# A change to a kernel

A Trainium2 kernel in raw Bass. Each change is traced through the code before it is run; then its result is given, and at the end why.

## The inputs

From the reference program:

~~~python
kernel_name = 'mk_lm_tower_d1_tok_ids1024_r4_e20548'
~~~

The reference program's inputs, by name, type and shape:

~~~text
x: int32 [128, 128]
L0_tok_freq_real_w: float32 [50257, 32]
L0_tok_freq_imag_w: float32 [50257, 32]
L0_tok_mode_weights: float32 [32]
L0_tok_phase_offset: float32 [32]
L0_tok_fte_w: float32 [64, 256]
L0_tok_fte_b: float32 [256]
L0_tok_pos_phases: float32 [1024, 256]
L0_tok_afno_wr: float32 [8, 32, 32, 32]
L0_tok_afno_wi: float32 [8, 32, 32, 32]
L0_tok_ln1_g: float32 [256]
L0_tok_ln1_b: float32 [256]
L0_tok_mlp_w1: float32 [256, 1024]
L0_tok_mlp_b1: float32 [1024]
L0_tok_mlp_w2: float32 [1024, 256]
L0_tok_mlp_b2: float32 [256]
L0_tok_ln2_g: float32 [256]
L0_tok_ln2_b: float32 [256]
L0_attn_Wqkv: float32 [256, 768]
L0_attn_Wproj: float32 [256, 256]
L0_ffn_w_gate: float32 [704, 256]
L0_ffn_w_up: float32 [704, 256]
L0_ffn_w_down: float32 [256, 704]
~~~

## The kernel

This version passes the check below. Parts that the changes do not touch are left out, as marked.

~~~python
from contextlib import ExitStack
import math
import numpy as np
import concourse.bass as bass
from concourse import mybir
F32 = mybir.dt.float32
F32R = mybir.dt.float32r
BF16 = mybir.dt.bfloat16
I32 = mybir.dt.int32
ALU = mybir.AluOpType
ACT = mybir.ActivationFunctionType
AX = mybir.AxisListType
P = 128
# ... lines 14 to 16 left out
N_HEAD = 16
# ... lines 18 to 21 left out
SEQS = 4
HP = 64
def after(eng, sem, value):
    if not isinstance(value, int) or value > 0:
        eng.wait_ge(sem, value)
def hold(eng, passed):
    eng.sem_inc(passed, 1)
def run_steps(eng, count, stages, lag_max, unroll=2):
    turns = count + lag_max
    head = -(-(lag_max + 3) // unroll) * unroll
    tail = head + (count - head) // unroll * unroll
    def turn(t, static):
        for lag, fn in stages:
            if isinstance(t, int) and not 0 <= t - lag < count:
                continue
            fn(t - lag, (static - lag) % unroll)
    for t in range(min(head, turns)):
        turn(t, t)
    if tail > head:
        with eng.Fori(head // unroll, tail // unroll) as r:
            for u in range(unroll):
                turn(r * unroll + u, head + u)
    for t in range(max(tail, head), turns):
        turn(t, t)
def tower(nc, a, c, out):
    B, T = a["x"].shape[1], a["x"].shape[0]
    V, FEAT = a["table"].shape
    D = a["fte_w"].shape[1]
    M = FEAT // 2
# ... lines 51 to 53 left out
    DH = D // N_HEAD
# ... lines 55 to 61 left out
    with ExitStack() as whole:
        def sb_in(stack):
            return lambda name, shape, dt=F32: stack.enter_context(nc.sbuf_tensor(name, shape, dt))
        def ps_in(stack):
            return lambda name, shape, dt=F32: stack.enter_context(nc.psum_tensor(name, shape, dt))
        def sem(name):
            return whole.enter_context(nc.semaphore(name))
        sb = sb_in(whole)
        passed_dve, passed_pe, passed_pool = sem("passed_dve"), sem("passed_pe"), sem("passed_pool")
        residual = nc.dram_tensor("residual", [B, T, D], F32, kind="Internal").ap()
        mixed = nc.dram_tensor("mixed", [B, T, D], F32, kind="Internal").ap()
        attended = nc.dram_tensor("attended", [B, T, D], F32, kind="Internal").ap()
        ident = sb("ident", [P, P])
        ident_bf = sb("ident_bf", [P, P], BF16)
        causal_neg = sb("causal_neg", [P, 4, P], BF16)
# ... lines 77 to 102 left out
        with ExitStack() as ph:
# ... lines 104 to 123 left out
            ps_t = [pb(f"ps_t{i}", [P, 512]) for i in range(4)]
# ... lines 125 to 137 left out
            def _(sp):
# ... lines 139 to 150 left out
                sp.dma_start(ident_bf[:, :], c["ident_bf"]).then_inc(loaded_tables, 16)
                sp.dma_start(causal_neg[:, :, :], c["causal_neg"]).then_inc(loaded_tables, 16)
# ... lines 153 to 159 left out
            def _(act):
# ... lines 161 to 177 left out
                nc.scalar.activation(small[:, 1:2], small[:, 0:1], ACT.Exp).then_inc(act_chain, 1)
# ... lines 179 to 205 left out
            def moves():
                for n, (dst, src, _) in enumerate(tile_jobs()):
                    yield dst, ps_t[n % 4][0:dst.shape[0], 0:dst.shape[1]]
            @block.vector
            def _(dve):
# ... lines 211 to 220 left out
                step(v.tensor_scalar(small[:, 2:3], small[:, 1:2], 1.0, None, ALU.add))
                dve.wait_ge(act_chain, 2)
                step(v.tensor_scalar(small[:, 4:5], mode_w[:, :], 0.0, None, ALU.max))
                step(v.tensor_tensor(small[:, 5:6], small[:, 4:5], small[:, 3:4], ALU.add))
# ... lines 225 to 228 left out
                def reduce_angle(phi, k, y, z):
                    step(v.tensor_scalar(k, phi, 1.0 / TWO_PI, BIG, ALU.mult, ALU.add))
                    step(v.tensor_scalar(k, k, BIG, None, ALU.subtract))
                    step(v.scalar_tensor_tensor(out=y, in0=k, scalar=-C1, in1=phi, op0=ALU.mult, op1=ALU.add))
                    step(v.scalar_tensor_tensor(out=y, in0=k, scalar=-C2, in1=y, op0=ALU.mult, op1=ALU.add))
                    step(v.scalar_tensor_tensor(out=y, in0=k, scalar=-C3, in1=y, op0=ALU.mult, op1=ALU.add))
                    step(v.tensor_scalar(y, y, PI_IN, -PI_IN, ALU.min, ALU.max))
                    step(v.tensor_scalar(z.bitcast(I32), y.bitcast(I32), SIGN_BIT, None, ALU.bitwise_or))
                    step(v.tensor_scalar(z, z, math.pi / 2, None, ALU.add))
# ... lines 238 to 247 left out
                step(v.scalar_tensor_tensor(out=w_embed[0:FEAT, 0:D], in0=feat_im[:, :], scalar=small[:, 15:16],
                                            in1=feat_re[:, :], op0=ALU.mult, op1=ALU.add))
# ... lines 250 to 252 left out
                def quantise(x2, n):
# ... lines 254 to 257 left out
                    step(v.tensor_reduce(q_max[:, 0:n], x3, AX.X, ALU.max, apply_absolute_value=True))
# ... lines 259 to 264 left out
                    step(v.tensor_tensor(y, y, p, ALU.add))
                    step(v.tensor_tensor(y, y, p, ALU.subtract))
# ... lines 267 to 276 left out
            def _(pe):
                pe.wait_ge(loaded_tables, 16 * TABLES)
                for n, (dst, src, part) in enumerate(tile_jobs()):
# ... lines 280 to 282 left out
                    nc.tensor.transpose(ps_t[n % 4][0:dst.shape[0], 0:dst.shape[1]], src,
                                        ident[0:rows, 0:rows]).then_inc(w_transposed, 1)
        spec_stack = ExitStack()
        spectrum = spec_stack.enter_context(nc.sbuf_tensor("spectrum", [P, HALVES, MC, B], F32))
        with ExitStack() as ph:
            tb, pb = sb_in(ph), ps_in(ph)
            tokens = tb("tokens", [P, B], I32)
# ... lines 290 to 306 left out
            def _(sp):
# ... lines 308 to 311 left out
                run_steps(sp, B, [(0, store)], 0)
                for s in range(2):
                    sp.wait_ge(res_stored[s], 16 * (B // 2))
            @block.gpsimd
            def _(pool):
# ... lines 317 to 326 left out
                run_steps(pool, B, [(0, gather)], 0)
            @block.scalar
            def _(act):
# ... lines 330 to 332 left out
                def evacuate_feats(i, s):
                    act.wait_ge(feats_turned, i + 1)
                    after(act, embedded, i - 1)
                    nc.scalar.copy(feats_t[s][0:FEAT, :], ps_ft[s][0:FEAT, 0:P]).then_inc(feats_t_ready, 1)
                def write_spectrum(i, s):
                    act.wait_ge(dft_done, i + 1)
                    nc.scalar.copy(spectrum[:, :, :, bass.ds(i, 1)].rearrange("p h m b -> p (h m) b"),
                                   ps_dft[s][:, 0:HALVES * MC].rearrange("p (m b) -> p m b", b=1)).then_inc(spec_written, 1)
                run_steps(act, B, [(1, evacuate_feats), (2, write_spectrum)], 2)
            @block.tensor
            def _(pe):
# ... lines 344 to 359 left out
                run_steps(pe, B, [(1, embed), (2, transform)], 2)
            @block.vector
            def _(dve):
                def rotate(i, s):
# ... lines 364 to 369 left out
                    nc.vector.tensor_tensor(emb[s][:, :], rotated[s][:, 0:D], rotated[s][:, D:2 * D], ALU.add).then_inc(emb_ready, 1)
                run_steps(dve, B, [(1, rotate)], 2)
        with ExitStack() as ph:
# ... lines 373 to 376 left out
            clipped = [tb(f"clipped{s}", [P, 2, 2, B]) for s in range(2)]
            ps_mix = [pb(f"ps_mix{s}", [P, 2, 2, B]) for s in range(4)]
            mix_zeroed, mix_loaded, mix_negated = sem("mix_zeroed"), sem("mix_loaded"), sem("mix_negated")
            mix_done, mix_clipped, mix_written = sem("mix_done"), sem("mix_clipped"), sem("mix_written")
            PAIRS = M // 2
# ... lines 382 to 386 left out
            def _(sp):
                for h in range(HALVES):
                    if h == 0:
                        sp.wait_ge(mix_zeroed, 2)
                    else:
                        sp.wait_ge(mix_done, h * PAIRS)
# ... lines 393 to 398 left out
            def _(act):
                for h in range(HALVES):
                    act.wait_ge(mix_loaded, 16 * 2 * NB4 * (h + 1))
                    if h:
                        act.wait_ge(mix_done, h * PAIRS)
                    nc.scalar.mul(w_n[:, :, :], w_i[:, :, :], -1.0).then_inc(mix_negated, 1)
            @block.tensor
            def _(pe):
                for h in range(HALVES):
                    pe.wait_ge(mix_loaded, 16 * 2 * NB4 * (h + 1))
                    pe.wait_ge(mix_negated, h + 1)
                    for q in range(PAIRS):
                        n = h * PAIRS + q
                        after(pe, mix_written, n - 3)
                        for e in range(2):
# ... lines 414 to 416 left out
                            nc.tensor.matmul(acc[:, e, :, :].rearrange("p c b -> p (c b)"), w_r[:, m, :],
                                             spectrum[:, h, 2 * m:2 * m + 2, :].rearrange("p c b -> p (c b)"),
                                             start=True, stop=False, skip_group_check=True)
                            nc.tensor.matmul(acc[:, e, 0, :], w_n[:, m, :], im, start=False, stop=False, skip_group_check=True)
                            last = nc.tensor.matmul(acc[:, e, 1, :], w_i[:, m, :], re, start=False, stop=True, skip_group_check=True)
                        last.then_inc(mix_done, 1)
            @block.vector
            def _(dve):
                nc.vector.memset(w_i[:, :, :], 0.0).then_inc(mix_zeroed, 1)
                for h in range(HALVES):
                    for q in range(PAIRS):
                        n = h * PAIRS + q
# ... lines 429 to 433 left out
                        nc.vector.tensor_tensor(spectrum[:, h, 4 * q:4 * q + 4, :].rearrange("p (e c) b -> p e c b", e=2),
                                                ps_mix[n % 4][:, :, :, :], clipped[n % 2][:, :, :, :],
                                                ALU.subtract).then_inc(mix_written, 1)
        N = B // SEQS
        with ExitStack() as ph:
# ... lines 439 to 445 left out
            stats = one("stats", [P, SEQS, 6])
# ... lines 447 to 471 left out
            LAG = 3
# ... lines 473 to 476 left out
            def _(sp):
# ... lines 478 to 483 left out
                run_steps(sp, N, [(0, load), (3, store)], LAG)
# ... lines 485 to 487 left out
            def _(pool):
# ... lines 489 to 492 left out
                def norm1(i, s):
                    pool.wait_ge(tm_mv1, i + 1)
                    nc.gpsimd.tensor_tensor(rs1[:, :], mv1[:, :, 1], eps_t[:, 0:SEQS], ALU.add).then_inc(tm_rs1, 1)
                    pool.wait_ge(tm_rs1, 2 * i + 1)
                    nc.gpsimd.tensor_tensor(rs1[:, :], rs1[:, :], neg_half[:, :], ALU.pow).then_inc(tm_rs1, 1)
                def scale1(i, s):
# ... lines 499 to 502 left out
                    nc.gpsimd.tensor_tensor(xb[s][:, :, :], y1[:, :, :], bcast_seq(ln1_b), ALU.add).then_inc(tm_xb, 1)
                def bias2(i, s):
                    pool.wait_ge(tm_xb, 2 * i + 1)
                    pool.wait_ge(tm_xt, HALVES * (i + 1))
                    nc.gpsimd.tensor_tensor(xb[s][:, :, :], xb[s][:, :, :], bcast_seq(b2), ALU.add).then_inc(tm_xb, 1)
                def norm2(i, s):
                    pool.wait_ge(tm_mv2, i + 1)
                    nc.gpsimd.tensor_tensor(rs2[:, :], mv2[:, :, 1], eps_t[:, 0:SEQS], ALU.add).then_inc(tm_rs2, 1)
                    pool.wait_ge(tm_rs2, 2 * i + 1)
                    nc.gpsimd.tensor_tensor(rs2[:, :], rs2[:, :], neg_half[:, :], ALU.pow).then_inc(tm_rs2, 1)
                def scale2(i, s):
# ... lines 514 to 517 left out
                    nc.gpsimd.tensor_tensor(h_out[s][:, :, :], y2[:, :, :], bcast_seq(ln2_b), ALU.add).then_inc(tm_out, 1)
                run_steps(pool, N, [(1, norm1), (1, scale1), (0, pick), (1, bias2), (2, norm2), (2, scale2)], LAG)
            @block.scalar
            def _(act):
                def take_modes(i, s):
                    for k in range(2):
                        act.wait_ge(tm_turned, 2 * i + k + 1)
                        after(act, tm_inv, i)
                        nc.scalar.copy(modes_t[:, k, :], ps_a[k][:, 0:HALVES * P]).then_inc(tm_modes_t, 1)
# ... lines 527 to 531 left out
                def take_x(i, s):
                    for k in range(HALVES):
                        act.wait_ge(tm_xt, HALVES * i + k + 1)
                        after(act, tm_up, HIDT * (i - 1))
                        nc.scalar.copy(x1t[s][:, k, :], ps_a[k][:, :]).then_inc(tm_x1t, 1)
                run_steps(act, N, [(1, take_modes), (2, gelu), (1, take_x)], LAG)
            @block.tensor
            def _(pe):
                def inverse(i, s):
# ... lines 541 to 548 left out
                    for k in range(2):
                        pe.wait_ge(tm_modes_t, 2 * i + k + 1)
                        for e in range(2):
                            r = slice(MC * e, MC * e + MC)
                            last = nc.tensor.matmul(ps_x[:, e, k * D:(k + 1) * D], idft[r, :], modes_t[r, k, :], start=True, stop=True)
                    last.then_inc(tm_inv, 1)
                def up(i, s):
# ... lines 556 to 562 left out
                def turn_x(i, s):
# ... lines 564 to 569 left out
                def down(i, s):
# ... lines 571 to 577 left out
                run_steps(pe, N, [(1, inverse), (2, up), (1, turn_x), (2, down)], LAG)
            @block.vector
            def _(dve):
                def norm(i, x, st, st_sem, mv, mv_sem, rs_sem, rs, y, n_sem, y_used, y_count):
# ... lines 582 to 592 left out
                    for b in range(SEQS):
                        last = nc.vector.tensor_scalar(y[:, b, :], x[:, b, :], mv[:, b, 0:1], rs[:, b:b + 1], ALU.subtract, ALU.mult)
                    last.then_inc(n_sem, 1)
                def first(i, s):
# ... lines 597 to 599 left out
                    nc.vector.tensor_tensor(x1[:, :, :].rearrange("p (k e) d -> p e k d", e=2),
                                            ps_x[:, :, :].rearrange("p e (k d) -> p e k d", k=2),
                                            res_in[s][:, :, :].rearrange("p (k e) d -> p e k d", e=2), ALU.add).then_inc(tm_x1, 1)
                    dve.wait_ge(tm_x1, i + 1)
                    norm(i, x1, stats, tm_st1, mv1, tm_mv1, tm_rs1, rs1, y1, tm_n1, tm_xb, 2 * i - 1)
                def second(i, s):
# ... lines 606 to 608 left out
                    nc.vector.tensor_tensor(x2[:, :, :].rearrange("p b d -> p (b d)"), ps_y[:, :, :].rearrange("p a n -> p (a n)"),
                                            xb[s][:, :, :].rearrange("p b d -> p (b d)"), ALU.add).then_inc(tm_x2, 1)
                    dve.wait_ge(tm_x2, i + 1)
                    norm(i, x2, stats2, tm_st2, mv2, tm_mv2, tm_rs2, rs2, y2, tm_n2, tm_out, i)
                run_steps(dve, N, [(1, first), (2, second)], LAG)
        spec_stack.close()
        with ExitStack() as ph:
# ... lines 616 to 618 left out
            QK = 2 * N_HEAD
            PAIRS = N_HEAD // 2
            MAXC = 3 * DH
# ... lines 622 to 628 left out
            v_aug = slots(4, "at_v_aug", [P, N_HEAD, DH + 1])
# ... lines 630 to 632 left out
            stack = two("at_stack", [P, QK, HP])
            neg_max = tb("at_neg_max", [P, N_HEAD])
            kt = two("at_kt", [P, PAIRS, P], F32R)
            kt_diag = two("at_kt_diag", [P, PAIRS, 2, P], F32R)
            qt = two("at_qt", [P, PAIRS, P], F32R)
            qmt_diag = tb("at_qmt_diag", [P, PAIRS, 2, P], F32R)
            probs = two("at_probs", [P, N_HEAD, P])
            inv = tb("at_inv", [P, N_HEAD])
            yv = two("at_yv", [P, D])
            yt = two("at_yt", [P, HALVES, P])
            h_new = two("at_h_new", [P, D])
            ps_s = pb("ps_s", [P, N_HEAD, P])
            ps_t = pb("ps_tr", [P, 2, 4, P])
# ... lines 646 to 652 stand in the diff
            at_turned, at_taken = sem("at_turned"), sem("at_taken")
            at_qk = sem("at_qk")
            at_rot, at_roped, at_split, at_copied = sem("at_rot"), sem("at_roped"), sem("at_split"), sem("at_copied")
            at_s, at_max, at_max_split, at_st2, at_exp, at_mask = (sem("at_s"), sem("at_max"), sem("at_max_split"),
                                                                   sem("at_st2"), sem("at_exp"), sem("at_mask"))
            at_o, at_inv, at_y, at_proj, at_new = sem("at_o"), sem("at_inv"), sem("at_y"), sem("at_proj"), sem("at_new")
            at_stored = [sem(f"at_stored{s}") for s in range(2)] * 2
            at_pads_set, at_wq_scaled = sem("at_pads_set"), sem("at_wq_scaled")
# ... lines 661 to 667 stand in the diff
                if isinstance(i, int):
                    return (jobs_before(what, i) + n) % 2
                return (s * JOBS + steady_jobs(what) + n) % 2
            def count(t, upto):
                return sum(n * sum(1 for u in range(t) if 0 <= u - lag < B)
                           + (n if ORDER.index(w) < upto and 0 <= t - lag < B else 0) for w, (lag, n) in TURN.items())
            def steady_jobs(what):
                steady = LAG + 2
                return count(steady, ORDER.index(what)) - JOBS * (steady - TURN[what][0])
            def jobs_before(what, i):
                lag = TURN[what][0]
                if isinstance(i, int) and i < 0:
                    return -JOBS
                if isinstance(i, int):
                    return count(i + lag, ORDER.index(what))
                return i * JOBS + steady_jobs(what)
# ... lines 684 to 686 left out
            def _(sp):
# ... lines 688 to 690 left out
                def load_again(i, s):
                    after(sp, at_new, i - 1)
                    sp.dma_start(h_again[s][:, :], seq(mixed, i)).then_inc(at_again[s], 16)
                def store(i, s):
                    sp.wait_ge(at_new, i + 1)
                    sp.dma_start(seq(attended, i), h_new[s][:, :]).then_inc(at_stored[s], 16)
                run_steps(sp, B, [(0, load), (5, load_again), (7, store)], LAG, unroll=4)
                for s in range(2):
                    sp.wait_ge(at_stored[s], 16 * (B // 2))
            @block.gpsimd
            def _(pool):
                for s in range(2):
                    nc.gpsimd.memset(stack[s][:, :, :], 0.0).then_inc(at_pads_set, 1)
                    pool.wait_ge(at_pads_set, 2 * s + 1)
                    nc.gpsimd.memset(stack[s][:, N_HEAD:QK, MAXC:MAXC + 2], 1.0).then_inc(at_pads_set, 1)
                for s in range(4):
                    nc.gpsimd.memset(v_aug[s][:, :, DH:DH + 1], 1.0).then_inc(at_pads_set, 1)
                for tile in (kt_diag[0], kt_diag[1], qmt_diag):
                    nc.gpsimd.memset(tile[:, :, :, :].bitcast(I32), 0).then_inc(at_pads_set, 1)
                def norm(i, s):
                    pool.wait_ge(at_mv, i + 1)
                    nc.gpsimd.tensor_tensor(rs[s][:, :], mv[s][:, 1:2], eps_t[:, 0:1], ALU.add).then_inc(at_rs, 1)
                    pool.wait_ge(at_rs, 2 * i + 1)
                    nc.gpsimd.tensor_tensor(rs[s][:, :], rs[s][:, :], neg_half[:, 0:1], ALU.pow).then_inc(at_rs, 1)
                def rope_add(i, s):
                    pool.wait_ge(at_rot, 3 * (i + 1))
                    after(pool, at_split, 3 * i)
# ... lines 718 to 729 stand in the diff
                run_steps(pool, B, [(1, norm), (2, rope_add), (4, mask)], LAG, unroll=4)
            @block.scalar
            def _(act):
                nc.scalar.mul(wqkv[:, :, 0:D], wqkv[:, :, 0:D], 1.0 / math.sqrt(DH)).then_inc(at_wq_scaled, 1)
                def take(what, n, i, s, dst, tiles):
                    act.wait_ge(at_turned, jobs_before(what, i) + n + 1)
                    nc.scalar.copy(dst, tiles(ps_t[:, bank_of(what, n, i, s), :, :])).then_inc(at_taken, 1)
                pair_of = lambda bank: bank[:, 0:2, :]
                four_of = lambda bank: bank
                def take_x(i, s):
                    after(act, at_qk, i - 1)
                    take("x", 0, i, s, xnt[s][:, :, :], pair_of)
                def take_y(i, s):
# ... lines 743 to 749 stand in the diff
                            take(what, n, i, s, dst[:, 4 * n:4 * n + 4, :], four_of)
                def take_v(i, s):
                    after(act, at_o, i - 3)
                    if isinstance(i, int) and i == 0:
# ... lines 754 to 773 stand in the diff
                    after(pe, at_taken, jobs_before(what, i) + n - 1)
                def turn(what, n, i, s, tiles):
                    bank_free(what, n, i)
                    for k, tile in enumerate(tiles):
                        last = nc.tensor.transpose(ps_t[:, bank_of(what, n, i, s), k, :], tile, ident[:, :])
                    last.then_inc(at_turned, 1)
                def pair(s, first, p):
# ... lines 781 to 786 stand in the diff
                    turn("y", 0, i, s, [yv[s][:, k * P:(k + 1) * P] for k in range(HALVES)])
# ... lines 788 to 793 stand in the diff
                    pe.wait_ge(at_taken, jobs_before("x", i) + 1)
                    after(pe, at_rot, 3 * i)
                    if isinstance(i, int) and i == 0:
                        pe.wait_ge(at_wq_scaled, 1)
                    for k in range(HALVES):
                        last = nc.tensor.matmul(ps_qk[:, :], xnt[s][:, k, :], wqkv[:, k, 0:2 * D], start=(k == 0), stop=(k == HALVES - 1))
                    last.then_inc(at_qk, 1)
                def project_out(i, s):
                    pe.wait_ge(at_taken, jobs_before("y", i) + 1)
                    for k in range(HALVES):
                        last = nc.tensor.matmul(ps_o[:, 0:D], yt[s][:, k, :], wproj[:, k, :], start=(k == 0), stop=(k == HALVES - 1))
                    last.then_inc(at_proj, 1)
# ... lines 806 to 823 stand in the diff
                    for k in range(HALVES):
# ... lines 825 to 848 stand in the diff
                    dve.wait_ge(at_in[s], (i - s % 2) * 8 + 16)
                    nc.vector.bn_stats(st[:, :], h_in[s][:, :]).then_inc(at_st, 1)
                    dve.wait_ge(at_st, i + 1)
                    hold(dve, passed_dve)
                    nc.vector.bn_aggr(mv[s][:, :], st[:, :]).then_inc(at_mv, 1)
                def normalise_x(i, s):
                    dve.wait_ge(at_mv, i + 1)
                    dve.wait_ge(at_rs, 2 * (i + 1))
                    after(dve, at_turned, jobs_before("x", i - 2) + 1)
                    nc.vector.tensor_scalar(xn[s][:, :], h_in[s][:, :], mv[s][:, 0:1], rs[s][:, 0:1], ALU.subtract, ALU.mult).then_inc(at_xn, 1)
                def rope(i, s):
# ... lines 860 to 862 left out
                    wide = lambda t: t.rearrange("p (o d) -> p o d", o=1).to_broadcast([P, QK, t.shape[1]])
                    nc.vector.tensor_tensor(r_cos[:, :, :], qk, wide(rope_cos[:, :]), ALU.mult).then_inc(at_rot, 1)
                    nc.vector.tensor_tensor(r_sin[:, :, 0:DH:2], qk[:, :, 1:DH:2], wide(rope_sin[:, 0:DH:2]), ALU.mult).then_inc(at_rot, 1)
                    nc.vector.tensor_tensor(r_sin[:, :, 1:DH:2], qk[:, :, 0:DH:2], wide(rope_sin[:, 1:DH:2]), ALU.mult).then_inc(at_rot, 1)
                def add(i, s):
                    dve.wait_ge(at_proj, i + 1)
# ... lines 869 to 887 stand in the diff
                def normalise(i, s):
                    dve.wait_ge(at_o, i + 1)
                    after(dve, at_y, i)
                    nc.vector.reciprocal(inv[:, :], outs[:, :, DH]).then_inc(at_inv, 1)
                    dve.wait_ge(at_inv, i + 1)
                    after(dve, at_turned, jobs_before("y", i - 2) + 1)
                    nc.vector.tensor_tensor(yv[s][:, :].rearrange("p (h d) -> p h d", d=DH), outs[:, :, 0:DH],
# ... lines 895 to 901 stand in the diff
                    nc.vector.tensor_tensor(stack[s][:, 0:N_HEAD, 2 * DH:3 * DH].bitcast(F32R), roped[:, 0:N_HEAD, :],
                                            high[:, 0:N_HEAD, :], ALU.subtract).then_inc(at_split, 1)
# ... lines 904 to 910 stand in the diff
            NX, NH = D // QBLOCK, FF // QBLOCK
            HALF = FF // 2
            h_in = two("ff_h_in", [P, D])
            h_again = two("ff_h_again", [P, D])
            st = tb("ff_st", [P, 6])
            mv = two("ff_mv", [P, 2])
# ... lines 917 to 947 left out
            LAG = 6
# ... lines 949 to 956 left out
            def _(sp):
# ... lines 958 to 966 left out
                run_steps(sp, B, [(0, load), (5, load_again), (6, store)], LAG)
                for s in range(2):
                    sp.wait_ge(ff_stored[s], 16 * (B // 2))
            @block.gpsimd
            def _(pool):
                def norm(i, s):
                    pool.wait_ge(ff_mv, i + 1)
                    after(pool, ff_xn, i - 1)
                    nc.gpsimd.tensor_tensor(rs[s][:, :], mv[s][:, 1:2], eps_t[:, 0:1], ALU.add).then_inc(ff_rs, 1)
                    nc.gpsimd.tensor_tensor(neg_mean[s][:, :], mv[s][:, 0:1], neg_one[:, 0:1], ALU.mult).then_inc(ff_rs, 1)
                    pool.wait_ge(ff_rs, 3 * i + 2)
                    nc.gpsimd.tensor_tensor(rs[s][:, :], rs[s][:, :], neg_half[:, 0:1], ALU.pow).then_inc(ff_rs, 1)
                def scale_x(i, s):
                    pool.wait_ge(ff_xr, i + 1)
                    after(pool, ff_xt, i - 1)
                    nc.gpsimd.tensor_tensor(blocks(xq[s]), blocks(xr[s]), per_block(xs[s], NX), ALU.mult).then_inc(ff_xq, 1)
                def scale_h(i, s):
                    pool.wait_ge(ff_hr, i + 1)
                    after(pool, ff_ht, i - 1)
                    nc.gpsimd.tensor_tensor(blocks(hq[s]), blocks(hr[s]), per_block(hsc[s], NH), ALU.mult).then_inc(ff_hq, 1)
                run_steps(pool, B, [(1, norm), (4, scale_h), (2, scale_x)], LAG)
            @block.scalar
            def _(act):
                def centre_x(i, s):
                    act.wait_ge(ff_in[s], (i - s) * 8 + 16)
                    act.wait_ge(ff_rs, 3 * (i + 1))
                    after(act, ff_xn, i)
                    nc.scalar.activation(xc[:, :], h_in[s][:, :], ACT.Identity, bias=neg_mean[s][:, 0:1]).then_inc(ff_xc, 1)
                    act.wait_ge(ff_xc, i + 1)
                    after(act, ff_xchain, 5 * (i - 2) + 4)
                    nc.scalar.activation(xn[s][:, :], xc[:, :], ACT.Copy, scale=rs[s][:, 0:1]).then_inc(ff_xn, 1)
                def take_x(i, s):
# ... lines 999 to 1001 left out
                def silu_of(i, s):
# ... lines 1003 to 1005 left out
                def above_one_h(i, s):
# ... lines 1007 to 1009 left out
                def above_one_x(i, s):
                    act.wait_ge(ff_xchain, 5 * (i + 1))
                    after(act, ff_xr, i)
                    nc.scalar.activation(xa[:, :], xp[:, :], ACT.Relu, bias=neg_round[:, 0:1], scale=ROUND).then_inc(ff_xa, 1)
                def take_h(i, s):
                    act.wait_ge(ff_ht, i + 1)
                    after(act, ff_dn, i - 1)
                    last_full = FFT_ - 1
                    nc.scalar.mul(hqt[s][:, 0:last_full, :].rearrange("p t n -> p (t n)"),
                                  ps_ht[:, :, :].rearrange("p a n -> p (a n)")[:, 0:last_full * P], -1.0)
                    nc.scalar.mul(hqt[s][0:FFL, last_full, :], ps_ht[0:FFL, last_full // 4, (last_full % 4) * P:(last_full % 4 + 1) * P],
                                  -1.0).then_inc(ff_hqt, 1)
                run_steps(act, B, [(3, take_x), (2, centre_x), (5, take_h), (3, silu_of), (4, above_one_h), (2, above_one_x)], LAG)
            @block.tensor
            def _(pe):
                def turn_x(i, s):
                    pe.wait_ge(ff_xq, i + 1)
                    after(pe, ff_xqt, i)
                    for k in range(HALVES):
                        last = nc.tensor.transpose(ps_xt[:, k * P:(k + 1) * P], xq[s][:, k * P:(k + 1) * P], ident[:, :])
                    last.then_inc(ff_xt, 1)
                def product(i, s, banks):
                    for n in banks:
# ... lines 1033 to 1036 left out
                def gate(i, s):
# ... lines 1038 to 1040 left out
                def up(i, s):
                    after(pe, ff_hid, i)
                    product(i, s, (2, 3)).then_inc(ff_up, 1)
                def turn_h(i, s):
# ... lines 1045 to 1047 left out
                        w = P if t < FFT_ - 1 else FFL
                        last = nc.tensor.transpose(ps_ht[0:w, t // 4, (t % 4) * P:(t % 4 + 1) * P], hq[s][:, t * P:t * P + w], ident[:, :])
                    last.then_inc(ff_ht, 1)
                def down(i, s):
                    pe.wait_ge(ff_hqt, i + 1)
                    after(pe, ff_new, i)
                    for t in range(FFT_):
                        w = P if t < FFT_ - 1 else FFL
                        last = nc.tensor.matmul(ps_dn[:, 0:D], hqt[s][0:w, t, :], w_dn[0:w, t, :], start=(t == 0), stop=(t == FFT_ - 1))
                    last.then_inc(ff_dn, 1)
                run_steps(pe, B, [(3, turn_x), (5, turn_h), (3, gate), (3, up), (5, down)], LAG)
            @block.vector
            def _(dve):
                v = nc.vector
                def stats(i, s):
                    dve.wait_ge(ff_in[s], (i - s) * 8 + 16)
                    after(dve, ff_rs, 3 * (i - 1))
                    v.bn_stats(st[:, :], h_in[s][:, :]).then_inc(ff_st, 1)
                    dve.wait_ge(ff_st, i + 1)
                    hold(dve, passed_dve)
                    v.bn_aggr(mv[s][:, :], st[:, :]).then_inc(ff_mv, 1)
                def x_amax(i, s):
                    dve.wait_ge(ff_xn, i + 1)
                    after(dve, ff_xchain, 5 * i)
                    v.tensor_reduce(xm[:, :], blocks(xn[s]), AX.X, ALU.max, apply_absolute_value=True).then_inc(ff_xchain, 1)
# ... lines 1073 to 1079 left out
                def x_divide(i, s):
# ... lines 1081 to 1084 left out
                def x_power(i, s):
# ... lines 1086 to 1088 left out
                def x_round_up(i, s):
                    dve.wait_ge(ff_xa, i + 1)
                    v.scalar_tensor_tensor(out=xy[:, :], in0=xa[:, :], scalar=ROUND, in1=xy[:, :], op0=ALU.add, op1=ALU.add).then_inc(ff_xup, 1)
                def x_round_down(i, s):
                    dve.wait_ge(ff_xup, i + 1)
                    after(dve, ff_xq, i - 1)
                    v.scalar_tensor_tensor(out=xr[s][:, :], in0=xa[:, :], scalar=ROUND, in1=xy[:, :], op0=ALU.add, op1=ALU.subtract).then_inc(ff_xr, 1)
# ... lines 1096 to 1101 left out
                def h_amax(i, s):
                    dve.wait_ge(ff_hid, i + 1)
                    v.tensor_reduce(hm[:, :], blocks(hid), AX.X, ALU.max, apply_absolute_value=True).then_inc(ff_hchain, 1)
# ... lines 1105 to 1111 left out
                def h_divide(i, s):
# ... lines 1113 to 1116 left out
                def h_power(i, s):
# ... lines 1118 to 1120 left out
                def h_round_up(i, s):
                    dve.wait_ge(ff_ha, i + 1)
                    v.scalar_tensor_tensor(out=hy[:, :], in0=ha[:, :], scalar=ROUND, in1=hy[:, :], op0=ALU.add, op1=ALU.add).then_inc(ff_hup, 1)
                def h_round_down(i, s):
                    dve.wait_ge(ff_hup, i + 1)
                    v.scalar_tensor_tensor(out=hr[s][:, :], in0=ha[:, :], scalar=ROUND, in1=hy[:, :], op0=ALU.add, op1=ALU.subtract).then_inc(ff_hr, 1)
                def add(i, s):
                    dve.wait_ge(ff_dn, i + 1)
                    dve.wait_ge(ff_again[s], (i - s) * 8 + 16)
                    after(dve, ff_stored[s], (i - s) * 8)
                    v.tensor_tensor(o_new[s][:, :], ps_dn[:, 0:D], h_again[s][:, :], ALU.add).then_inc(ff_new, 1)
                run_steps(dve, B, [(4, h_product), (4, h_amax), (2, x_amax), (4, h_scale), (2, x_scale), (4, h_inverse), (2, x_inverse),
                                   (4, h_divide), (2, x_divide), (4, h_power), (2, x_power), (1, stats), (6, add),
                                   (4, h_round_up), (2, x_round_up), (4, h_round_down), (2, x_round_down)], LAG)
def constants():
    T, M, DH = 128, 32, 16
    t = np.arange(T, dtype=np.float64)
    m = np.arange(M, dtype=np.float64)
    ang = 2 * np.pi * np.outer(t, m) / T
    dft = np.stack([np.cos(ang), -np.sin(ang)], axis=-1).reshape(T, 2 * M) / np.sqrt(T)
    twice = np.where(m == 0, 1.0, 2.0)[:, None]
    inv = np.stack([twice * np.cos(ang.T), -twice * np.sin(ang.T)], axis=1).reshape(2 * M, T) / np.sqrt(T)
    freq = (1.0 / np.float32(ROPE_BASE) ** (np.arange(0, DH, 2, dtype=np.float32) / np.float32(DH))).astype(np.float32)
# ... lines 1144 to 1149 left out
    return {
        "ident": np.eye(P, dtype=np.float32),
        "ident_bf": np.eye(P).astype(bf16),
        "causal_neg": np.ascontiguousarray(np.broadcast_to(neg[:, None, :], (P, 4, P))).astype(bf16),
# ... lines 1154 to 1192 left out
~~~

## The check

Each version is built for the chip and then run in the instruction-level simulator with its race detector on. The run must end, and the outputs must be finite and agree with the reference within bounds. A version can fail by a data race, a semaphore race, a deadlock, NaN or inf, wrong values, a read of memory that it has not written, or a refusal by the build. The simulator fills memory that was never written with NaN and refuses most reads of bytes that still belong to an earlier tile. The race detector takes semaphore waits and drains, with what follows from them, as order. Queue order serves between TensorE's matmuls and transposes, except in the row-tile case below; on another engine it does not order a compute instruction's write after an earlier compute instruction's read, whatever the distance. It also counts as data races, when nothing orders them, two engines on one PSUM bank and 32-partition quadrant, reads included; two matmuls from different row tiles of one tiling mode into one bank and quadrant; and two Pool instructions in which different Q7 cores both read or both write the same 16 partitions, the cores being counted from each operand's start partition. A wait on an engine's compute instruction covers its earlier compute instructions. Most reads of SBUF or PSUM bytes last written under another tensor's name are refused, padding included.

## Change 1, to the kernel above

~~~diff
--- before.py
+++ after.py
@@ -646,7 +646,7 @@
             ps_o = pb("ps_o", [P, 512])
             ps_qk = pb("ps_qk", [P, 512])
             outs = ps_o[:, 0:N_HEAD * (DH + 1)].rearrange("p (h e) -> p h e", e=DH + 1)
-            at_diag = sem("at_diag")
+            at_diag, at_qm_second = sem("at_diag"), sem("at_qm_second")
             at_in = [sem(f"at_in{s}") for s in range(2)] * 2
             at_again = [sem(f"at_again{s}") for s in range(2)] * 2
             at_st, at_mv, at_rs, at_xn = sem("at_st"), sem("at_mv"), sem("at_rs"), sem("at_xn")
@@ -661,7 +661,7 @@
             LAG = 7
             PADS = 2 * 2 + 4 + 3
             block = ph.enter_context(nc.Block())
-            TURN = {"k": (3, 2), "q": (3, 2), "v": (2, 1), "y": (6, 1), "qm": (4, 2), "x": (1, 1)}
+            TURN = {"k": (3, 2), "q": (3, 2), "y": (6, 1), "qm0": (4, 1), "v": (2, 1), "qm1": (4, 1), "x": (1, 1)}
             ORDER = list(TURN)
             JOBS = sum(n for _, n in TURN.values())
             def bank_of(what, n, i, s):
@@ -718,12 +718,12 @@
                     after(pool, at_copied, i)
                     nc.gpsimd.tensor_tensor(roped[:, :, :], r_cos[:, :, :], r_sin[:, :, :], ALU.add).then_inc(at_roped, 1)
                     pool.wait_ge(at_roped, i + 1)
-                    after(pool, at_turned, jobs_before("qm", i - 2) + 2)
+                    after(pool, at_turned, jobs_before("qm1", i - 2) + 1)
                     hold(pool, passed_pool)
                     nc.gpsimd.tensor_copy(stack[s][:, 0:N_HEAD, DH:2 * DH].bitcast(F32R), roped[:, 0:N_HEAD, :])
                     nc.gpsimd.tensor_copy(stack[s][:, N_HEAD:QK, 2 * DH:3 * DH].bitcast(F32R), roped[:, N_HEAD:QK, :]).then_inc(at_copied, 1)
                 def mask(i, s):
-                    pool.wait_ge(at_exp, i + 1)
+                    pool.wait_ge(at_exp, 2 * (i + 1))
                     hold(pool, passed_pool)
                     nc.gpsimd.affine_select(out=probs[s][:, :, :], in_=probs[s][:, :, :], compare_op=ALU.is_ge, fill=0.0,
                                             base=0, pattern=[[0, N_HEAD], [1, P]], channel_multiplier=-1).then_inc(at_mask, 1)
@@ -743,7 +743,7 @@
                     after(act, at_proj, i - 1)
                     take("y", 0, i, s, yt[s][:, :, :], pair_of)
                 def take_kq(i, s):
-                    after(act, at_st2, i - 1)
+                    after(act, at_st2, 2 * (i - 1))
                     after(act, at_diag, 2 * (i - 1))
                     for what, dst in (("k", kt[s]), ("q", qt[s])):
                         for n in range(2):
@@ -754,20 +754,22 @@
                         act.wait_ge(at_pads_set, PADS)
                     take("v", 0, i, s, v_aug[s][:, :, 0:DH],
                          lambda bank: bank[:, 0:2, :].rearrange("p k (h d) -> p (k h) d", d=DH))
-                def take_qm(i, s):
-                    after(act, at_st2, i)
-                    for n in range(2):
-                        act.wait_ge(at_turned, jobs_before("qm", i) + n + 1)
-                        for e in range(2):
-                            r = slice(HP * e, HP * (e + 1))
-                            last = nc.scalar.copy(qmt_diag[r, 4 * n:4 * n + 4, e, :], ps_t[r, bank_of("qm", n, i, s), :, :])
-                        last.then_inc(at_taken, 1)
-                def exp(i, s):
-                    act.wait_ge(at_st2, i + 1)
-                    after(act, at_o, i - 1)
-                    nc.scalar.activation(probs[s][:, :, :].rearrange("p h q -> p (h q)"),
-                                         ps_s[:, :, :].rearrange("p h q -> p (h q)"), ACT.Exp).then_inc(at_exp, 1)
-                run_steps(act, B, [(3, take_kq), (2, take_v), (6, take_y), (4, take_qm), (4, exp), (1, take_x)], LAG, unroll=4)
+                def take_qm(g):
+                    def fn(i, s):
+                        act.wait_ge(at_turned, jobs_before(f"qm{g}", i) + 1)
+                        after(act, at_st2, 2 * i - 1 + g)
+                        nc.scalar.copy(qmt_diag[0:HP, 4 * g:4 * g + 4, 0, :], ps_t[0:HP, bank_of(f"qm{g}", 0, i, s), :, :]).then_inc(at_taken, 1)
+                    return fn
+                def exp(g):
+                    def fn(i, s):
+                        act.wait_ge(at_st2, 2 * i + g + 1)
+                        after(act, at_o, i - 1)
+                        half = slice(8 * g, 8 * g + 8)
+                        nc.scalar.activation(probs[s][:, half, :].rearrange("p h q -> p (h q)"),
+                                             ps_s[:, half, :].rearrange("p h q -> p (h q)"), ACT.Exp).then_inc(at_exp, 1)
+                    return fn
+                run_steps(act, B, [(3, take_kq), (6, take_y), (4, take_qm(0)), (2, take_v), (4, take_qm(1)),
+                                   (4, exp(0)), (4, exp(1)), (1, take_x)], LAG, unroll=4)
             @block.tensor
             def _(pe):
                 def bank_free(what, n, i):
@@ -781,6 +783,7 @@
                     return stack[s][:, first + 2 * p:first + 2 * p + 2, :].rearrange("p h e -> p (h e)")
                 def turn_x(i, s):
                     pe.wait_ge(at_xn, i + 1)
+                    after(pe, at_qm_second, 2 * (i - 3) + 1)
                     turn("x", 0, i, s, [xn[s][:, k * P:(k + 1) * P] for k in range(HALVES)])
                 def turn_y(i, s):
                     pe.wait_ge(at_y, i + 1)
@@ -788,6 +791,7 @@
                 def turn_k(i, s):
                     pe.wait_ge(at_split, 3 * (i + 1))
                     pe.wait_ge(at_copied, i + 1)
+                    after(pe, at_qm_second, 2 * (i - 2) + 2)
                     for n in range(2):
                         turn("k", n, i, s, [pair(s, N_HEAD, 4 * n + k) for k in range(4)])
                 def project_qk(i, s):
@@ -806,18 +810,20 @@
                 def turn_q(i, s):
                     for n in range(2):
                         turn("q", n, i, s, [pair(s, 0, 4 * n + k) for k in range(4)])
-                def scores(i, s):
-                    after(pe, at_exp, i)
-                    for b in range(4):
-                        nc.tensor.matmul(ps_s[:, 4 * b:4 * b + 4, :].rearrange("p j q -> p (j q)"), ident_bf[:, :],
-                                         causal_neg[:, :, :].rearrange("p j q -> p (j q)"), start=True, stop=False, skip_group_check=True)
-                    pe.wait_ge(at_taken, jobs_before("q", i) + 2)
-                    pe.wait_ge(at_diag, 2 * (i + 1))
-                    for p in range(PAIRS):
-                        last = nc.tensor.matmul(ps_s[:, 2 * p:2 * p + 2, :].rearrange("p e k -> p (e k)"), qt[s][:, p, :],
-                                                kt_diag[s][:, p, :, :].rearrange("p e k -> p (e k)"),
-                                                start=False, stop=True, skip_group_check=True)
-                    last.then_inc(at_s, 1)
+                def scores(g):
+                    def fn(i, s):
+                        after(pe, at_exp, 2 * i - 1 + g)
+                        for b in (2 * g, 2 * g + 1):
+                            nc.tensor.matmul(ps_s[:, 4 * b:4 * b + 4, :].rearrange("p j q -> p (j q)"), ident_bf[:, :],
+                                             causal_neg[:, :, :].rearrange("p j q -> p (j q)"), start=True, stop=False, skip_group_check=True)
+                        pe.wait_ge(at_taken, jobs_before("q", i) + 2)
+                        pe.wait_ge(at_diag, 2 * (i + 1))
+                        for p in range(4 * g, 4 * g + 4):
+                            last = nc.tensor.matmul(ps_s[:, 2 * p:2 * p + 2, :].rearrange("p e k -> p (e k)"), qt[s][:, p, :],
+                                                    kt_diag[s][:, p, :, :].rearrange("p e k -> p (e k)"),
+                                                    start=False, stop=True, skip_group_check=True)
+                        last.then_inc(at_s, 1)
+                    return fn
                 def project_v(i, s):
                     pe.wait_ge(at_taken, jobs_before("x", i) + 1)
                     bank_free("v", 0, i)
@@ -825,24 +831,32 @@
                         last = nc.tensor.matmul(ps_t[:, bank_of("v", 0, i, s), 0:2, :].rearrange("p k n -> p (k n)"), xnt[s][:, k, :],
                                                 wqkv[:, k, 2 * D:3 * D], start=(k == 0), stop=(k == HALVES - 1))
                     last.then_inc(at_turned, 1)
-                def values(i, s):
-                    pe.wait_ge(at_mask, i + 1)
-                    after(pe, at_new, i)
-                    for h in range(N_HEAD):
-                        last = nc.tensor.matmul(outs[:, h, :], probs[s][:, h, :], v_aug[s][:, h, :], start=True, stop=True)
-                    last.then_inc(at_o, 1)
-                def turn_qm(i, s):
-                    pe.wait_ge(at_max_split, 2 * (i + 1))
-                    for n in range(2):
-                        turn("qm", n, i, s, [pair(s, 0, 4 * n + k) for k in range(4)])
-                def scores_t(i, s):
-                    pe.wait_ge(at_taken, jobs_before("qm", i) + 2)
-                    for p in range(PAIRS):
-                        last = nc.tensor.matmul(ps_s[:, 2 * p:2 * p + 2, :].rearrange("p e q -> p (e q)"), kt[s][:, p, :],
-                                                qmt_diag[:, p, :, :].rearrange("p e q -> p (e q)"), start=True, stop=True)
-                    last.then_inc(at_st2, 1)
-                run_steps(pe, B, [(4, scores), (3, turn_k), (3, turn_q), (2, project_v), (6, turn_y), (4, turn_qm),
-                                  (6, project_out), (4, scores_t), (2, project_qk), (5, values), (1, turn_x)], LAG, unroll=4)
+                def values(g):
+                    def fn(i, s):
+                        pe.wait_ge(at_mask, i + 1)
+                        after(pe, at_new, i)
+                        for h in range(8 * g, 8 * g + 8):
+                            last = nc.tensor.matmul(outs[:, h, :], probs[s][:, h, :], v_aug[s][:, h, :], start=True, stop=True)
+                        if g == 1:
+                            last.then_inc(at_o, 1)
+                    return fn
+                def turn_qm(g):
+                    def fn(i, s):
+                        pe.wait_ge(at_max_split, 4 * i + 2 * g + 2)
+                        turn(f"qm{g}", 0, i, s, [pair(s, 0, 4 * g + k) for k in range(4)])
+                    return fn
+                def scores_t(g):
+                    def fn(i, s):
+                        pe.wait_ge(at_taken, jobs_before(f"qm{g}", i) + 1)
+                        pe.wait_ge(at_qm_second, 2 * i + g + 1)
+                        for p in range(4 * g, 4 * g + 4):
+                            last = nc.tensor.matmul(ps_s[:, 2 * p:2 * p + 2, :].rearrange("p e q -> p (e q)"), kt[s][:, p, :],
+                                                    qmt_diag[:, p, :, :].rearrange("p e q -> p (e q)"), start=True, stop=True)
+                        last.then_inc(at_st2, 1)
+                    return fn
+                run_steps(pe, B, [(4, scores(0)), (4, scores(1)), (3, turn_k), (3, turn_q), (6, turn_y), (4, turn_qm(0)), (2, project_v),
+                                  (4, turn_qm(1)), (6, project_out), (4, scores_t(0)), (4, scores_t(1)), (5, values(0)),
+                                  (2, project_qk), (5, values(1)), (1, turn_x)], LAG, unroll=4)
             @block.vector
             def _(dve):
                 def stats(i, s):
@@ -869,19 +883,29 @@
                     dve.wait_ge(at_again[s], (i - s % 2) * 8 + 16)
                     after(dve, at_stored[s], (i - s % 2) * 8)
                     nc.vector.tensor_tensor(h_new[s][:, :], ps_o[:, 0:D], h_again[s][:, :], ALU.add).then_inc(at_new, 1)
-                def row_max(i, s):
-                    dve.wait_ge(at_s, i + 1)
-                    after(dve, at_max_split, 2 * i)
-                    nc.vector.tensor_reduce(neg_max[:, :], ps_s[:, :, :], AX.X, ALU.max, negate=True).then_inc(at_max, 1)
-                    dve.wait_ge(at_max, i + 1)
-                    dve.wait_ge(at_turned, jobs_before("q", i) + 2)
-                    high, low = stack[s][:, 0:N_HEAD, MAXC], stack[s][:, 0:N_HEAD, MAXC + 1]
-                    nc.vector.tensor_copy(high.bitcast(F32R), neg_max[:, :]).then_inc(at_max_split, 1)
-                    dve.wait_ge(at_max_split, 2 * i + 1)
-                    nc.vector.tensor_tensor(low.bitcast(F32R), neg_max[:, :], high, ALU.subtract).then_inc(at_max_split, 1)
+                def row_max(g):
+                    def fn(i, s):
+                        half = slice(8 * g, 8 * g + 8)
+                        dve.wait_ge(at_s, 2 * i + g + 1)
+                        after(dve, at_max_split, 4 * (i - 1) + 2 * g + 2)
+                        nc.vector.tensor_reduce(neg_max[:, half], ps_s[:, half, :], AX.X, ALU.max, negate=True).then_inc(at_max, 1)
+                        dve.wait_ge(at_max, 2 * i + g + 1)
+                        dve.wait_ge(at_turned, jobs_before("q", i) + 2)
+                        high, low = stack[s][:, half, MAXC], stack[s][:, half, MAXC + 1]
+                        nc.vector.tensor_copy(high.bitcast(F32R), neg_max[:, half]).then_inc(at_max_split, 1)
+                        dve.wait_ge(at_max_split, 4 * i + 2 * g + 1)
+                        nc.vector.tensor_tensor(low.bitcast(F32R), neg_max[:, half], high, ALU.subtract).then_inc(at_max_split, 1)
+                    return fn
+                def take_qm(g):
+                    def fn(i, s):
+                        dve.wait_ge(at_turned, jobs_before(f"qm{g}", i) + 1)
+                        after(dve, at_st2, 2 * i - 1 + g)
+                        nc.vector.tensor_copy(qmt_diag[HP:P, 4 * g:4 * g + 4, 1, :],
+                                              ps_t[HP:P, bank_of(f"qm{g}", 0, i, s), :, :]).then_inc(at_qm_second, 1)
+                    return fn
                 def diagonal(i, s):
                     dve.wait_ge(at_taken, jobs_before("k", i) + 2)
-                    after(dve, at_s, i - 1)
+                    after(dve, at_s, 2 * (i - 1))
                     for e in range(2):
                         r = slice(HP * e, HP * e + MAXC)
                         nc.vector.tensor_copy(kt_diag[s][r, :, e, :], kt[s][r, :, :]).then_inc(at_diag, 1)
@@ -895,7 +919,7 @@
                                             inv[:, :].rearrange("p (h o) -> p h o", o=1).to_broadcast([P, N_HEAD, DH]), ALU.mult).then_inc(at_y, 1)
                 def split(i, s):
                     dve.wait_ge(at_roped, i + 1)
-                    after(dve, at_turned, jobs_before("qm", i - 2) + 2)
+                    after(dve, at_turned, jobs_before("qm1", i - 2) + 1)
                     high = stack[s][:, :, 0:DH]
                     nc.vector.tensor_copy(high.bitcast(F32R), roped[:, :, :]).then_inc(at_split, 1)
                     dve.wait_ge(at_split, 3 * i + 1)
@@ -904,7 +928,8 @@
                     nc.vector.tensor_tensor(stack[s][:, N_HEAD:QK, DH:2 * DH].bitcast(F32R), roped[:, N_HEAD:QK, :],
                                             high[:, N_HEAD:QK, :], ALU.subtract).then_inc(at_split, 1)
                 dve.wait_ge(at_pads_set, PADS)
-                run_steps(dve, B, [(1, stats), (4, row_max), (3, diagonal), (1, normalise_x), (6, add), (2, rope), (5, normalise), (2, split)], LAG, unroll=4)
+                run_steps(dve, B, [(4, row_max(0)), (4, row_max(1)), (4, take_qm(0)), (4, take_qm(1)), (6, add), (3, diagonal),
+                                   (1, stats), (1, normalise_x), (2, rope), (5, normalise), (2, split)], LAG, unroll=4)
         with ExitStack() as ph:
             tb, pb = sb_in(ph), ps_in(ph)
             two = lambda name, shape, dt=F32: [tb(f"{name}{s}", shape, dt) for s in range(2)]
~~~

### Trace

1. Hunks in order.
 - `at_qm_second` is a new semaphore.
 - `TURN` splits "qm" into "qm0" and "qm1" and reorders to k, q, y, qm0, v, qm1, x.
 - Pool: the stack WAR wait becomes `jobs_before("qm1", i - 2) + 1`, and `mask` waits for `2 * (i + 1)` on `at_exp`.
 - ACT: `take_kq` counts `at_st2` in twos. `take_qm(g)` copies only partitions 0–63, and `exp(g)` works by half of `ps_s`.
 - PE: `turn_x` and `turn_k` wait on `at_qm_second`. `scores`, `values`, `turn_qm` and `scores_t` are split by half, and the run order changes.
 - DVE: `row_max(g)` works by half, and a new `take_qm(g)` copies partitions 64–127. `diagonal` and `split` get new counts, and the stage order changes.

2. Job numbering: does the PE's issue order agree with `TURN`? The PE list gives turn_k, turn_q, turn_y, turn_qm(0), project_v, turn_qm(1), turn_x for the jobs that raise `at_turned`. That is k, q, y, qm0, v, qm1, x, with lags 3, 3, 6, 4, 2, 4, 1 as in `TURN`. `JOBS` is 2+2+1+1+1+1+1 = 9. The ACT list takes kq, y, qm0, v, qm1, x, the same order. With `unroll=4`, four turns add 36 jobs, an even number, so `(s * JOBS + steady_jobs(what) + n) % 2` keeps its parity. The counts agree.

3. Score halves in `ps_s`, four banks, with g=0 on banks 0–1 and g=1 on banks 2–3. `scores(0)` at i waits `at_exp` >= 2i-1, which is exp(0) of i-1. `scores(1)` waits 2i. `scores_t(g)` overwrites after `at_taken` of qm g, whose transposes needed `at_max_split` >= 4i+2g+2, raised after the `tensor_reduce` of that half was waited for. `exp(g)` waits `at_st2` >= 2i+g+1. For i=0 the values are 1 and 2, and for i=5 they are 11 and 12. No two engines share a bank here without a wait.

4. `row_max(g)`: per i there are four increments of `at_max_split`, reaching 4i+1 to 4i+4 in DVE order. The wait 4i+2g+1 sits between the copy and the subtract of the same half, and 4(i-1)+2g+2 covers the last read of that `neg_max` half. `at_max` reaches 2i+g+1. These close.

5. `qmt_diag` is written by two engines: ACT at [0:64, e=0] and DVE at [64:128, e=1]. The bytes are disjoint, and the remaining zeros come from Pool's memset. DVE waits `PADS` before its loop; ACT waits it in `take_v` at i=0, which runs at lag 2 and so before `take_qm` at lag 4. Both wait `at_st2` >= 2i-1+g, the matching half of i-1. `scores_t(g)` waits both `at_taken` and `at_qm_second`. Both engines read the same `ps_t` bank, but partitions 0–63 and 64–127 are different quadrants, and the Trainium skill's PSUM page states that different quadrants of one bank do not collide.

6. `ps_t` bank reuse: `ps_t` is [P, 2, 4, P] fp32, so each of its two slots is one 2 KiB bank. Job m uses bank m % 2. `bank_free` waits `after(pe, at_taken, jobs_before(what, i) + n - 1)`, meaning that job m-2 was taken. Formerly ACT alone took every job. Now `at_taken` covers only the ACT half of qm0 and qm1, and DVE's read needs `at_qm_second`. Which job next writes qm0's bank?
 A middle turn numbers k 0–1, q 2–3, y 4, qm0 5, v 6, qm1 7, x 8, relative to the turn's base. So qm0 and qm1 share a parity, and qm1 is the next writer of qm0's bank. k's first job of the next turn (9) follows qm1, and x (8) follows v (6).

7. k after qm1: `after(pe, at_qm_second, 2 * (i - 2) + 2)` with k at lag 3. The qm1 of the previous turn has index t-5 = i-2, and the count is exact. The wait in `turn_x`, `2 * (i - 3) + 1`, names qm0 of the same turn, but x writes the bank of v in steady state.

8. qm1 after qm0: does a line order `turn_qm(1)` after DVE's `take_qm(0)` of the same i? `turn_qm(1)` has `pe.wait_ge(at_max_split, 4 * i + 2 * g + 2)`, that is 4i+4, then `bank_free`. The DVE list runs row_max(0), row_max(1), take_qm(0), take_qm(1), so 4i+4 is raised by row_max(1), ahead of `take_qm(0)`, and says nothing of it. `bank_free` gives ACT's half copy only. ACT's `take_qm(0)` waits `at_turned` and `at_st2`, neither of which DVE's copy feeds.

9. Could `project_v` between them carry the order? It waits `at_taken` for x and the bank of job m-2, which is y, both ACT increments. The first PE waits on `at_qm_second` in that turn that reach 2i+1 are in `scores_t(0)`, `scores_t(1)` and `turn_x`, all later in the list. None helps the earlier transposes.

10. By hand for i=0 at t=4, without y: qm0 is job 4 of the turn, v 5, qm1 6, again a gap of two. `take_qm(0)` on DVE reads `ps_t[64:128, bank]` once row_max(1) is past. PE meets `at_max_split` >= 4 at the same moment, and ACT's copy needs no row_max(1), so it may well be done. PE then writes four transposes of 128 partitions into that bank. Read and write meet in quadrants 2 and 3, unordered. The last turns drop v (from t=B+2), so qm0 and qm1 part there; the middle turns do not.

11. Remaining places. `values(0)` has no increment, but `values(1)` follows on PE and `at_o` covers both. `mask` waits `at_exp` 2(i+1), both halves. `exp` waits `at_o` >= i-1 for a two-slot `probs`. For a cycle: `take_qm(1)` on DVE needs turn_qm(1), which needs row_max(1) and ACT's takes, all earlier in their queues; `add` needs project_out, ahead of scores_t. No cycle appears. Operands are legal: DVE and ACT read PSUM and write fp32-size data.

12. Forecast: the waits on `at_qm_second` fit an order with qm0, qm1 and x adjacent, but project_v stands between the qm halves, so qm1 reuses qm0's bank while DVE may still read it. This pair is unordered on every schedule in the ordinary turns. Damaged values could follow on some timings, yet the race is met first.

Verdict before the run: it fails with a data race (chance of passing: 5 in 100).

### Result

The version failed with a data race.

~~~text
PsumBankConflict: PSUM bank conflict (core 0): PE WRITE(ps_tr) and the earlier DVE READ(ps_tr) both use PSUM bank 5, partitions 64-95, and nothing orders them: the earlier instruction is DVE instruction #1271 and engine PE is only synchronized with DVE instructions through #1270.
Prior Instruction I-6018 : DVE TensorCopy wait:S[at_turned]>=14 out=[dt.float32r@at_qmt_diag_set+131200:[[2048, 64], [256, 4], [1, 128]]] in=[dt.float32@ps_tr_set+66048:[[1024, 64], [1, 512]]]  update:S[at_qm_second]++1
Current Instruction I-4171 :  PE Matmult wait:S[at_taken]>=14 out=[dt.float32@ps_tr_set+512:[[1024, 128], [1, 128]]] in=[dt.float32@ident_set:[[128, 128], [1, 128]], dt.float32@at_stack0_set+512:[[2048, 128], [1, 128]]] start_tensor_calc=True stop_tensor_calc=True is_transpose=True tile_size=(128, 128) tile_position=(0, 0) 
~~~

## Trying a fix

Steps 8 and 10 found this. The DVE copy waiting `at_turned` >= 14 is `take_qm(0)` at i=0; the PE transpose waiting `at_taken` >= 14 is the first of `turn_qm(1)`. It lacks `at_qm_second` >= 2i+1, which belongs before `turn`.

~~~diff
--- before.py
+++ after.py
@@ -844,4 +844,5 @@
                     def fn(i, s):
                         pe.wait_ge(at_max_split, 4 * i + 2 * g + 2)
+                        after(pe, at_qm_second, 2 * i + g)
                         turn(f"qm{g}", 0, i, s, [pair(s, 0, 4 * g + k) for k in range(4)])
                     return fn
~~~

For g=1 the count 2i+1 is DVE's `take_qm(0)` of the same i, so its read ends before the bank is rewritten. For g=0 the count 2i repeats what `scores_t(1)` of i-1 waited for. That wait also covers later turns, including the last ones. DVE's copy needs only `turn_qm(0)` and `scores_t(0)` of i-1, both earlier on PE, so no cycle is expected. A fault hidden in left-out lines is the remaining risk. Chance of passing: 88 in 100.

The patched version passed the check.

The run confirms that the added wait closes the race and brings no deadlock; the patched version was not run on a chip. It cures the fault. At g=0 it adds no order, since `scores_t(1)` of i-1 already waited for 2i. Given up is the overlap of `turn_qm(1)` with DVE's `take_qm(0)`. "needs only" is short: the copy also queues behind `row_max(1)`, whose scores stand earlier on PE.

## Why change 1 failed

The deciding rule is the check's and that of the Trainium skill's PSUM page: two engines must not use one bank and quadrant unordered. Before the change ACT copied both halves before raising `at_taken`, so the wait in `bank_free` covered the whole read.

The page says a real collision raises an error and gives wrong reads, so on a chip the run can end with an error and wrong data when the two overlap.

The trace in hindsight. Step 8 decided it, with step 6's finding that qm0 and qm1 share a bank. Step 10's hand count is the pair in the message, at the first sequence. Step 9 holds: the earlier wait in `turn_k` reaches just 2i for the sequence concerned. The first result settles the doubt whether another chain of waits carries the order: PE was synchronized with DVE through #1270, and the copy is #1271. The patched version passed with one wait added in `turn_qm`, so no second fault stood behind this one in the check. Wrong values, named as possible in step 12, did not show in either result.

To carry over. When a copy out of a rotating PSUM bank is divided between two engines, check that each later writer of that bank is ordered after both engines' reads, by its own wait or by one that already stands before it, and recount which job is the next writer after the job order changes.
